# A change to a kernel

A Trainium2 kernel in raw Bass. Each change is traced through the code before it is run; then its result is given, and at the end why.

## The inputs

From the reference program:

~~~python
kernel_name = 'mk_hybrid_d1_jaxref_r8_65fd55'
~~~

The reference program's inputs, by name, type and shape:

~~~text
L0_attn_a_x: float32 [4, 1024, 128]
L0_attn_a_conv_w: float32 [128, 1, 4]
L0_attn_a_conv_b: float32 [128]
L0_attn_a_qk_w: float32 [256, 128]
L0_attn_a_v_w: float32 [256, 128]
L0_attn_a_g_w: float32 [256, 128]
L0_attn_a_g_b: float32 [256]
L0_attn_a_o_w: float32 [128, 256]
L0_attn_a_ln_g: float32 [128]
L0_attn_a_ln_b: float32 [128]
L0_attn_a_freqs: float32 [16, 16]
L0_attn_a_gamma: float32 [16, 1, 1]
L0_attn_b_Wq: float32 [128, 128]
L0_attn_b_Wk: float32 [128, 128]
L0_attn_b_Wv: float32 [128, 128]
L0_attn_b_Wo: float32 [128, 128]
L0_ffn_wqkv: float32 [2, 128, 1536]
L0_ffn_q_scale: float32 [2, 64]
L0_ffn_k_scale: float32 [2, 64]
L0_ffn_wo: float32 [2, 512, 128]
L0_ffn_ln_g: float32 [2, 128]
L0_ffn_ln_b: float32 [2, 128]
L0_ffn_w1: float32 [2, 128, 682]
L0_ffn_b1: float32 [2, 682]
L0_ffn_w2: float32 [2, 341, 128]
L0_ffn_b2: float32 [2, 128]
~~~

## The kernel

This version passes the check below. Parts that the changes do not touch are left out, as marked.

~~~python
import math
from contextlib import ExitStack
import concourse.bass as bass
from concourse import mybir
P = 128
NB, T = 4, 1024
NT = T // P
PAD = 4
EPS = 1e-5
F32 = mybir.dt.float32
F32R = mybir.dt.float32r
BF16 = mybir.dt.bfloat16
# ... lines 13 to 15 left out
DEPTH = 2
NH, DH = 8, 64
INNER = NH * DH
NPAIR = NH // 2
WIN = 64
WK = P + WIN
HID_DIM = P * 4 * 2 // 3
NHC = 3
HC = -(-HID_DIM // NHC)
# ... lines 25 to 29 left out
CT = 2
TABLES = 1 + 10 * CT + 1
BH, BD = 16, 8
BG = 4
NG = NB * BH // BG
PARTS = 2
TERMS = PARTS * PARTS * BD
NPAR, NPR = 2, 2
HROWS = P // NPAR
OFFSETS = HROWS - PARTS
VCOLS = 32
RING = 3
# ... lines 42 to 47 stand in the diff
    def at(self, g, k):
        return g * self.per + (self.credit + k)
def allocators(nc, ctx, prefix):
    def sb(name, shape, dt=F32):
        return ctx.enter_context(nc.sbuf_tensor(prefix + name, shape, dt))
    def ps(name, shape, dt=F32):
        return ctx.enter_context(nc.psum_tensor(prefix + name, shape, dt))
    def sem(name):
        return nc.alloc_semaphore(prefix + name)
    return sb, ps, sem
class Norm:
    def __init__(self, sem, keep, chunks, banks, dst, rs, sq):
        self.keep, self.chunks, self.banks = keep, chunks, banks
# ... lines 61 to 65 left out
        self.s_ln = sem("n_ln")
# ... lines 67 to 109 left out
def ffn_stage(nc, d, keep, stage):
    X, ident, identb = keep["X"], keep["ident"], keep["identb"]
    with nc.cleanup_on_exit(), ExitStack() as ctx:
        sb, ps, sem = allocators(nc, ctx, f"ffn{stage}_")
# ... lines 114 to 116 left out
        Wo = sb("Wo", [P, DEPTH, NPAIR, P])
# ... lines 118 to 120 left out
        COLS = sb("COLS", [P, DEPTH, 3])
        QS = sb("QS", [P, DEPTH, 2, DH])
# ... lines 123 to 131 left out
        QK = sb("QK", [P, 2, 2, NPAIR, P])
# ... lines 133 to 139 left out
        PB = sb("PB", [P, 2, 2, NPAIR, P])
        PT = sb("PT", [P, 2, NPAIR, P])
        OT = sb("OT", [P, 2, NPAIR, NB, P])
        H2, SQ2, RS, HN = (sb(name, [P, NB * P]) for name in ("H2", "SQ2", "RS", "HN"))
        G = sb("G", [HC, NHC, NB * P])
        AG = sb("AG", [HC, NHC, NB * P])
        w0_ps, w1_ps, s_ps, m_ps = (ps(n, [P, 2, 512]) for n in ("w0", "w1", "s", "m"))
        nsq, nrs = [SQ2, H2], [RS, HN]
        s_set, s_qkv, s_qkv1, s_mlp_w, s_wo, s_w2, s_bias, s_folded, s_w1, s_rope, s_rope1, s_scaled, s_zero = (
            sem(n) for n in ("set", "qkv", "qkv1", "mlp_w", "wo", "w2", "bias", "folded", "w1", "rope", "rope1",
                             "rope_scaled", "zero"))
        n_centred, n_squared, n_var, n_ln, n_rstd, n_out = (
            sem(n) for n in ("n_centred", "n_squared", "n_var", "n_ln", "n_rstd", "n_out"))
# ... lines 153 to 156 left out
        turned, qt, kt, v_mm, v_read = (sem(n) for n in ("turned", "qt", "kt", "v_mm", "v_read"))
        scores, negmax, probs, rden, normed = (
            sem(n) for n in ("scores", "negmax", "probs", "rden", "normed"))
        p_turned, pt, o, ot = (sem(n) for n in ("p_turned", "pt", "o", "ot"))
        gate_mm, value_mm, wo_mm, centre_mm, mean_mm, w2_mm = (
            sem(n) for n in ("gate_mm", "value_mm", "wo_mm", "centre_mm", "mean_mm", "w2_mm"))
# ... lines 163 to 168 left out
        def real(x):
            return 0 <= x < TILES
        def place(x):
            return x // (NT * NB), x // NB % NT, x % NB
        def mlp_at(i, phase):
# ... lines 174 to 177 left out
            at, lag = ahead[phase]
            if phase == "w2" and g - lag == LAST - 1:
                at = 2
            return g - lag if k == at and 0 <= g - lag < DEPTH * NT else None
        def mlp_bank(g, half, j):
            if g == LAST:
                bank = {(1, 0): w0_ps[0:HC, 0, :], (1, 1): w0_ps[0:HC, 1, :], (1, 2): w1_ps[0:HC, 0, :],
# ... lines 185 to 190 stand in the diff
            return b, low, high
        def centre_bank(t):
# ... lines 193 to 201 left out
        def _(sp):
# ... lines 203 to 206 left out
            def shifted_input(g):
                l, t = g // NT, g % NT
                if g == 0:
                    sp.wait_ge(s_set, 2)
# ... lines 211 to 256 left out
        def _(pe):
# ... lines 258 to 350 left out
            def attend(x):
                l, t, b = place(x)
                g = x // NB
                pe.wait_ge(pt, x + 1)
                pe.wait_ge(s_voff[b], 16 * (2 * g + 1))
                pe.wait_ge(kt, min(x + 3, TILES))
                if x >= 1:
                    pe.wait_ge(ot, x)
                for p in range(NPAIR):
                    for w in range(2):
                        for e in range(2):
                            head = slice((2 * p + e) * DH, (2 * p + e + 1) * DH)
                            values = Vcur[:, g % 2, b, head] if w else Voff[:, b, head]
                            last = pe.matmul(w1_ps[e * DH:(e + 1) * DH, 1, p * P + w * WIN:p * P + (w + 1) * WIN], values,
                                             PT[:, e, p, w * WIN:(w + 1) * WIN], start=True, stop=True)
                last.then_inc(o, 1)
# ... lines 367 to 375 left out
            for i in STEPS:
                g = mlp_at(i, "value1")
                if g is not None and g < LAST:
                    pe.wait_ge(gelu, 3 * g + 3)
                    hidden(g, 0, 1)
                if real(i + 2):
# ... lines 382 to 388 stand in the diff
                    pe.wait_ge(gelu, 3 * g + 2)
                    hidden(g, 1, 2)
                if real(i + 2):
                    project_v(i + 2)
                g = mlp_at(i, "value0")
# ... lines 394 to 399 stand in the diff
                    fold_bias()
                if norm_at(i) is not None:
                    norm_mean(norm_at(i))
                g = mlp_at(i, "w2")
                if g is not None:
# ... lines 405 to 409 left out
                    for j in range(NHC):
                        last = pe.matmul(m_ps[:, 1, :], W2[:, g // NT, j, :], AG[:, j, :], start=(j == 0),
                                         stop=(j == NHC - 1))
                    last.then_inc(w2_mm, 1)
                g = mlp_at(i, "centre")
                if g is not None:
                    pe.wait_ge(u, g + 1)
                    pe.wait_ge(s_h2[g % 2], 32 * (g // 2 + 1))
                    pe.matmul(m_ps[:, 0, :], keep["centre"][:, :], H2[:, :], start=True, stop=True).then_inc(centre_mm, 1)
# ... lines 419 to 469 left out
        def _(act):
# ... lines 471 to 476 left out
            def norm_rstd(t):
# ... lines 478 to 480 left out
                act.activation(nrs[t % 2][:, :], mean_bank(t), ACT.Ln, bias=keep["eps"][:, :]).then_inc(n_ln, 1)
                act.wait_ge(n_ln, t + 1)
# ... lines 483 to 488 left out
            def exps(x, e):
# ... lines 490 to 494 left out
                for p in range(NPAIR):
                    last = act.activation(PB[:, x % 2, e, p, :], s_ps[:, e, p * P:(p + 1) * P], ACT.Exp,
# ... lines 497 to 502 stand in the diff
            norm_rstd(1)
            norm_square(2)
            norm_rstd(2)
            for i in STEPS:
                g = mlp_at(i, "gate2")
                if g is not None:
# ... lines 509 to 512 left out
                    for n, j in enumerate((1, 0, 2)):
                        act.wait_ge(gate_mm, 3 * g + n + 1)
                        act.activation(G[:, j, :], mlp_bank(g, 1, j), ACT.Gelu,
                                       bias=B1[:, g // NT, 1, j:j + 1]).then_inc(gelu, 1)
                    act.preload_act_table_set("natural_log_exp_and_others")
                g = mlp_at(i - 1, "mean")
                if g is not None:
# ... lines 520 to 522 left out
                    act.activation(RS[:, :], m_ps[:, 1, :], ACT.Ln, bias=keep["eps"][:, :]).then_inc(lnvar, 1)
                    act.wait_ge(lnvar, g + 1)
                    act.activation(RS[:, :], RS[:, :], ACT.Exp, scale=-0.5).then_inc(rstd, 1)
                if real(i + 2):
                    x = i + 2
                    act.wait_ge(roped, x + 1)
                    if x >= 1:
# ... lines 530 to 543 stand in the diff
                    if x >= NB:
                        act.wait_ge(s_voff[x % NB], 16 * (2 * (x // NB) - 1))
# ... lines 546 to 551 stand in the diff
                    if g >= 1:
                        act.wait_ge(mean_mm, g)
                    act.activation(SQ2[:, :], m_ps[:, 0, :], ACT.Square).then_inc(sq2, 1)
                if norm_at(i) is not None:
                    norm_square(norm_at(i))
                if real(i):
                    exps(i, 0)
                    exps(i, 1)
                if real(i + 1):
                    x = i + 1
                    act.wait_ge(turned, 2 * x + 1)
                    if x >= 2:
                        act.wait_ge(scores, x - 1)
# ... lines 565 to 571 left out
        def _(dve):
            dve.memset(Y[:, :, 0:PAD], 0.0).then_inc(s_set, 1)
# ... lines 574 to 744 left out
def attn_a_stage(nc, d, keep):
    X, ident = keep["X"], keep["ident"]
    with nc.cleanup_on_exit(), ExitStack() as ctx:
        sb, ps, sem = allocators(nc, ctx, "attn_a_")
        XIN = sb("XIN", [P, NB, T])
        XN = sb("XN", [P, NB, PAD + T])
        Wq, Wv, Wg = sb("Wq", [P, CT, P]), sb("Wv", [P, CT, P]), sb("Wg", [P, CT, P])
        Wo, WoT, Woc = sb("Wo", [P, CT, P]), sb("WoT", [P, CT, P]), sb("Woc", [P, CT, P])
# ... lines 753 to 766 left out
        OUT = sb("OUT", [P, 2, CT, T])
# ... lines 768 to 771 left out
        XC = XIN
# ... lines 773 to 777 left out
        s_set, s_gp, s_tab, s_turns, s_trig, s_sin = (sem(n) for n in ("set", "gp", "tab", "turns", "trig", "sin"))
# ... lines 779 to 781 left out
        xt, xe, n_centred, n_squared, n_var, n_ln, n_rstd, n_out = (
            sem(n) for n in ("xt", "xe", "n_centred", "n_squared", "n_var", "n_ln", "n_rstd", "n_out"))
        wo_turned, wo_copied, wo_mm, wo_folded = (sem(n) for n in ("wo_turned", "wo_copied", "wo_mm", "wo_folded"))
# ... lines 785 to 787 left out
        kcos, v_mm, av, avg, summed, out_ready = (sem(n) for n in ("kcos", "v_mm", "av", "avg", "summed", "out_ready"))
# ... lines 789 to 1200 left out
def wait(eng, sem, value):
    if not isinstance(value, int) or value > 0:
        eng.wait_ge(sem, value)
def attn_b_stage(nc, d, keep):
    X = keep["X"]
    with nc.cleanup_on_exit(), ExitStack() as ctx:
        sb, ps, sem = allocators(nc, ctx, "attn_b_")
        XN = sb("XN", [P, NB, T])
        XE = sb("XE", [P, T])
        W = sb("W", [P, 4, P])
        Wv, Wo = sb("Wv", [P, P]), sb("Wo", [P, P])
# ... lines 1212 to 1215 left out
        VB = sb("VB", [P, NG, NT, BG, BD])
        VQ = sb("VQ", [P, 2, BG, NT, VCOLS])
        QS = sb("QS", [P, RING, NPR, T], F32R)
        KS = sb("KS", [P, RING, NPR, T], F32R)
        NX = sb("NX", [P, 2, 3, NPAR, NPR, 4])
# ... lines 1221 to 1235 stand in the diff
        n_centred, n_squared, n_var, n_ln, n_rstd, n_out = (sem("n_centred"), sem("n_squared"), sem("n_var"), sem("n_ln"),
                                                            sem("n_rstd"), sem("n_out"))
        ab_mm, v_mm, v_copied = sem("ab_mm"), sem("v_mm"), sem("v_copied")
# ... lines 1239 to 1242 left out
        FIRST_ROWS = BG * BD
        s_load = [sem(f"load{i}") for i in range(RING)]
        s_rows = [sem(f"rows{i}") for i in range(2)]
        s_back = [[sem(f"back{half}_{i}") for i in range(2)] for half in range(2)]
        s1_mm, s1_read, maxima, parts = sem("s1_mm"), sem("s1_read"), sem("maxima"), sem("parts")
        s2_mm, probs, pv, vq = sem("s2_mm"), sem("probs"), sem("pv"), sem("vq")
        o_read = [sem("o_read0"), sem("o_read1")]
# ... lines 1250 to 1256 stand in the diff
        def max_units(slot):
            i = MAX_TILES[slot]
            if i == 0:
                return [(par, P, [(0, 0, pr) for pr in range(NPR)] + [(4, 1, pr) for pr in range(NPR)])
                        for par in range(NPAR)]
            units = []
            for c in range(1 if i <= 4 else 2):
                packed = (i, c) in ((1, 0), (5, 1))
                width = min(512, (i + 1) * P - c * 512)
# ... lines 1266 to 1279 stand in the diff
        for n in range(-2, NG + 1):
            for slot in range(NT):
                m = max_group(n, slot)
                units = range(0 if m is None else len(max_units(slot)))
                for u in units[:1]:
                    s1_at[m, slot, u] = len(s1_at)
                if slot == TURN_SLOT and 0 <= n + 1 < NG:
# ... lines 1287 to 1306 stand in the diff
            return TA[:, w, :], TB[:, w, :]
        def rows_of(n, g):
            return slice(n % 4 * 32 + g * BD, n % 4 * 32 + (g + 1) * BD)
        def first_units():
            return sum(len(max_units(slot)) for slot in range(NT))
# ... lines 1312 to 1315 left out
        def _(sp):
# ... lines 1317 to 1320 left out
            sp.dma_start(Wv[:, :], d["WvT"]).then_inc(s_w, 16)
            sp.dma_start(causal[:, :, :, :], d["causal"]).then_inc(s_w, 16)
            sp.dma_start(Wo[:, :], d["WoT"]).then_inc(s_w, 16)
            def store_parts(b, w):
                sp.wait_ge(lower, 2 * b + w + 1)
                lo = 0 if b else FIRST_ROWS
                sp.dma_start(qk_dram[w][:, b * P + lo:(b + 1) * P, :].rearrange("a c t -> c a t"),
                             RP[lo:P, w, :, :].bitcast(F32)).then_inc(s_parts_out[w], 16)
# ... lines 1329 to 1367 left out
            def rows(m):
                sp.wait_ge(s1_read, s1_at["turn", m] + 1)
                for par in range(NPAR):
                    for a in range(PARTS):
                        at = par * HROWS + OFFSETS + a
                        of = (a * NPAR + par) * NPR * NT
                        sp.dma_start(QS[at:at + 1, m % RING, :, :].rearrange("a q t -> a (q t)").bitcast(F32),
                                     MT[of:of + NPR * NT, m % 2, :]).then_inc(s_rows[m % 2], 16)
# ... lines 1376 to 1385 left out
            for n in range(NG):
# ... lines 1387 to 1391 left out
                if n + 1 < NG:
                    rows(n + 1)
# ... lines 1394 to 1400 stand in the diff
                        store_parts(2, w)
                    store_out(0, 0)
            store_out(NG - 1, 1)
        @block.tensor
        def _(pe):
            def centre(c):
                if c >= 2:
                    pe.wait_ge(n_out, c - 1)
                pe.matmul(s1_ps[c % 2][:, :], keep["centre"][:, :], X[:, c * 512:(c + 1) * 512], start=True, stop=True)\
                  .then_inc(n_centred, 1)
            def mean(c):
# ... lines 1412 to 1418 stand in the diff
                    pe.wait_ge((s_wq, s_wk)[w], 16 * 4)
# ... lines 1420 to 1426 left out
                elif b:
# ... lines 1428 to 1439 stand in the diff
                for i in range(2):
# ... lines 1441 to 1455 stand in the diff
                mean(c)
# ... lines 1457 to 1472 left out
            def mask(at, par, kind, half, n, first):
                rows = rows_for(par, HROWS)
                pe.matmul(at, causal[rows, kind, half, 0:P],
                          causal[rows, kind, half:half + 1, P:P + HROWS].broadcast_to([HROWS, n, HROWS]), start=first,
                          stop=True, skip_group_check=True)
# ... lines 1478 to 1486 stand in the diff
                    at = bank[:, 0:n * width].rearrange("p (q w) -> p q w", q=n)
                    for half in range(2):
                        lo = width - P + half * HROWS
                        mask(at[:, :, lo:lo + HROWS], par, 0, half, n, half == 0)
                rows = rows_for(par, OFFSETS)
                for q, (i, c, pr) in enumerate(segments):
                    last = pe.matmul(bank[:, q * width:(q + 1) * width], QS[rows, m % RING, pr, i * P:(i + 1) * P],
                                     KS[rows, m % RING, pr, c * 512:c * 512 + width], start=not diagonal, stop=True,
                                     skip_group_check=True)
# ... lines 1496 to 1518 stand in the diff
                            at = bank[par].rearrange("p (q w) -> p q w", q=pack)[:, :, h * HROWS:(h + 1) * HROWS]
                            mask(at, par, 1, h, pack, h == 0)
# ... lines 1521 to 1593 stand in the diff
                            output_unit(b, half)
                return first
            first = 0
            for n in range(-2, NG + 1):
                first = step(n, first)
        @block.scalar
        def _(act):
            act.preload_act_table_set("natural_log_exp_and_others")
            def square(c):
# ... lines 1603 to 1605 left out
                act.activation(n_sq[:, c % 2, :], s1_ps[c % 2][:, :], ACT.Square).then_inc(n_squared, 1)
            def rstd(c):
# ... lines 1608 to 1614 stand in the diff
                act.wait_ge(rsum, 2 * b + w + 1)
                wait(act, s_parts_out[w], 16 * b)
                if b == 1:
                    act.wait_ge(s_first_rows, 16 * 2)
# ... lines 1619 to 1636 stand in the diff
            for c in range(2):
# ... lines 1638 to 1651 left out
            copy_values(0)
# ... lines 1653 to 1660 stand in the diff
            act.wait_ge(n_out, NCH)
            def inverse(b, half):
                cols = slice(half * 512, (half + 1) * 512)
                for i in range(2):
                    act.wait_ge(s_back[half][i], 32 * BG * (2 * b + 2))
                act.activation(DA[:, b % 2, cols], DA[:, b % 2, cols], ACT.Ln).then_inc(s_lden, 1)
# ... lines 1667 to 1707 stand in the diff
            act.wait_ge(s1_mm, s1_at["out", NB - 3, 1] + 1)
            for g in range(BG):
                act.dma_start(OA[rows_of(NG - 1, g), (NB - 1) % 2, 512:], OS[32 * g:32 * g + BD, (NG - 1) % 2, 512:])\
                   .then_inc(s_back[1][(NG - 1) % 2], 16)
# ... lines 1712 to 1714 left out
        def _(dve):
            def normed(c):
                dve.wait_ge(n_rstd, c + 1)
                dve.tensor_tensor(xn_half(c), s1_ps[c % 2][:, :], n_rs[:, c % 2, :], ALU.mult).then_inc(n_out, 1)
            def turn(b, w, i, h):
                half = slice(h * 512, (h + 1) * 512)
                dve.wait_ge(ab_mm, 8 * b + 4 * w + (2 * h + i if b else 2 * i + h) + 1)
                wait(dve, lower, (w + 1) * b)
# ... lines 1723 to 1749 left out
            def max_unit(m, slot, u):
                k = s1_at[m, slot, u]
                par, width, segments = max_units(slot)[u]
                n = len(segments)
                i, c, pr = segments[0]
# ... lines 1755 to 1761 stand in the diff
                    at = NX[:, m % 2, 2 if c else i // 4, par, pr:pr + n, i % 4]
                    bank = bank.rearrange("p (q w) -> p q w", q=n)
                dve.tensor_reduce(at, bank, AX_X, ALU.max, negate=True).then_inc(s1_read, 1)
            def maximum(m):
                i = m % 2
                dve.wait_ge(s1_read, last_max(m) + 1)
                nx = lambda c: NX[:, i, c, :, :, :].rearrange("p r q t -> p (r q t)")
                dve.tensor_tensor(nx(1), nx(1), nx(2), ALU.min).then_inc(maxima, 1)
            def turn_unit(m):
                k = s1_at["turn", m]
# ... lines 1772 to 1778 stand in the diff
                dve.tensor_tensor(OA[:, b % 2, cols], OA[:, b % 2, cols], DA[:, b % 2, cols], ALU.mult)\
                   .then_inc(s_scaled, 1)
            def output_unit(b, half):
# ... lines 1782 to 1788 stand in the diff
                    m = max_group(n, slot)
                    scores = range(0 if m is None else len(max_units(slot)))
                    for u in scores[:1]:
                        max_unit(m, slot, u)
                    if slot == TURN_SLOT and 0 <= n + 1 < NG:
# ... lines 1794 to 1808 left out
            dve.wait_ge(s1_read, len(s1_at))
        @block.gpsimd
        def _(pool):
# ... lines 1812 to 1821 left out
            pool.memset(VQ[:, :, :, :, BD:2 * BD], 1.0).then_inc(s_set, 1)
            pool.wait_ge(s_set, SETS)
            def add(b, w, a, c):
                pool.tensor_tensor(a, a, c, ALU.add).then_inc(rsum, 1)
            def turn_and_add(b, w):
                k = 4 * (b - 2) + 2 * w
                a, c = work_buffers(b, w)
                for i, at in enumerate((a, c)):
                    pool.wait_ge(held, k + i + 1)
                    pool.tensor_tensor(at, at, rope[:, 2 * w + i, :], ALU.mult).then_inc(rotated, 1)
# ... lines 1832 to 1840 left out
                    remainder(b, w)
# ... lines 1842 to 1848 stand in the diff
                i = m % 2
# ... lines 1850 to 1856 left out
                pool.wait_ge(parts, PARTS * m + 1)
                pool.tensor_tensor(part(1), nm, part(0).bitcast(F32), ALU.subtract).then_inc(parts, 1)
            for w in range(2):
                pool.wait_ge(turned, 8 + 4 * w + 4)
                add(1, w, *work_buffers(1, w))
# ... lines 1862 to 1870 stand in the diff
            values(1)
# ... lines 1872 to 1876 left out
            values(2)
            offsets(2)
# ... lines 1879 to 1892 stand in the diff
        sb, ps, sem = allocators(nc, ctx, "out_")
        O = sb("O", [P, NB * NT, P])
        bank = [ps(f"bank{i}", [P, 512]) for i in range(4)]
# ... lines 1896 to 1899 left out
        def _(pe):
            for n in range(N):
                if n >= 4:
                    pe.wait_ge(s_copied, n - 3)
                for i in range(4):
                    at = (4 * n + i) * P
                    last = pe.transpose(bank[n % 4][:, i * P:(i + 1) * P], X[:, at:at + P], ident[:, :])
                last.then_inc(s_turned, 1)
# ... lines 1908 to 1925 left out
        sb = lambda name, shape, dt=F32: ctx.enter_context(nc.sbuf_tensor(name, shape, dt))
        keep = {"X": sb("X", [P, NB * T]), "ident": sb("ident", [P, P]), "identb": sb("identb", [P, P], BF16),
                "mean": sb("mean", [P, P]), "centre": sb("centre", [P, P]), "eps": sb("eps", [P, 1])}
# ... lines 1929 to 1937 left out
    low, high, cut = m[..., 0:HROWS], m[..., HROWS:P], m[..., P:]
# ... lines 1939 to 1947 left out
    cut[0, 1, 0] = -3e38
# ... lines 1949 to 1962 left out
    half = np.arange(0, DH, 2, dtype=np.float32)
# ... lines 1964 to 2045 left out
~~~

## The check

Each version is built for the chip and then run in the instruction-level simulator with its race detector on. The run must end, and the outputs must be finite and agree with the reference within bounds. A version can fail by a data race, a semaphore race, a deadlock, NaN or inf, wrong values, a read of memory that it has not written, or a refusal by the build. The simulator fills memory that was never written with NaN and refuses most reads of bytes that still belong to an earlier tile.

## Change 1, to the kernel above

~~~diff
--- before.py
+++ after.py
@@ -42,6 +42,10 @@
 MAX_TILES = (4, 7, 6, 5, 3, 2, 1, 0)
 MAX_SPLIT = 4
 TURN_SLOT = 5
+PIECES_OF = [(0, j) for j in range(4)] + [(1, j) for j in range(8)]
+NPIECE = len(PIECES_OF)
+PRING, PLAG = 4, 2
+S1_BANKS = 3
 class Count:
     def __init__(self, sem, per, credit=0):
         self.sem, self.per, self.credit = sem, per, credit
@@ -185,6 +189,8 @@
                         (0, 0): w1_ps[0:HC, 1, :], (0, 1): s_ps[0:HC, 0, :], (0, 2): s_ps[0:HC, 1, :]}
                 return bank[half, j]
             return m_ps[0:HC, {(1, 0): 0, (1, 1): 1, (1, 2): 0, (0, 0): 1, (0, 1): 0, (0, 2): 1}[half, j], :]
+        def values_first(i):
+            return i % NB == 0 or not real(i + 2)
         def keys(x, w):
             l, t, b = place(x)
             low, high = t % 2, 2 + (t if w else t - 1) % 2
@@ -382,7 +388,7 @@
                     project_qk(i + 2)
                 if norm_at(i) is not None:
                     norm_centre(norm_at(i))
-                if real(i - 2):
+                if real(i - 2) and values_first(i):
                     attend(i - 2)
                 g = mlp_at(i, "gate2")
                 if g is not None and g < LAST:
@@ -394,6 +400,8 @@
                 if g is not None and g < LAST:
                     pe.wait_ge(hid, 3 * g + 1)
                     hidden(g, 0, 0)
+                if real(i - 2) and not values_first(i):
+                    attend(i - 2)
                 if real(i):
                     score(i)
                 if i == -1:
@@ -497,6 +505,13 @@
                                           bias=NM[:, x % 2, e, p:p + 1],
                                           accum_out=DEN[:, x % 2, e, p:p + 1])
                 last.then_inc(probs, 1)
+            def attended(x):
+                g, b = x // NB, x % NB
+                act.wait_ge(o, x + 1)
+                if g >= 2:
+                    act.wait_ge(wo_mm, g - 1)
+                act.activation(OT[:, g % 2, :, b, :], w1_ps[:, 1, :].rearrange("p (q c) -> p q c", c=P), ACT.Copy)\
+                   .then_inc(ot, 1)
             norm_square(0)
             norm_square(1)
             norm_rstd(0)
@@ -530,14 +545,8 @@
                         act.wait_ge(sumsq, x)
                     act.activation(SQ[:, :, :, :].rearrange("p c h e -> p c (h e)"), w0_ps[:, :, :], ACT.Square)\
                        .then_inc(squared, 1)
-                if real(i - 2):
-                    x = i - 2
-                    g, b = x // NB, x % NB
-                    act.wait_ge(o, x + 1)
-                    if g >= 2:
-                        act.wait_ge(wo_mm, g - 1)
-                    act.activation(OT[:, g % 2, :, b, :], w1_ps[:, 1, :].rearrange("p (q c) -> p q c", c=P), ACT.Copy)\
-                       .then_inc(ot, 1)
+                if real(i - 2) and values_first(i):
+                    attended(i - 2)
                 if real(i + 2):
                     x = i + 2
                     act.wait_ge(v_mm, x + 1)
@@ -546,6 +555,8 @@
                     if x >= 2 * NB:
                         act.wait_ge(o, x - 2 * NB + 1)
                     act.activation(Vcur[:, x // NB % 2, x % NB, :], w1_ps[:, 0, :], ACT.Copy).then_inc(v_read, 1)
+                if real(i - 2) and not values_first(i):
+                    attended(i - 2)
                 g = mlp_at(i, "centre")
                 if g is not None:
                     act.wait_ge(centre_mm, g + 1)
@@ -1221,15 +1232,15 @@
         NP = sb("NP", [P, 2, PARTS, NPAR * NPR, 2, 4], F32R)
         zeros = sb("zeros", [P, BG, 4])
         MT = sb("MT", [PARTS * BG * NT, 2, P])
-        PT = sb("PT", [P, 2, BG, T])
+        PT = sb("PT", [P, PRING, BG, 512])
         OS = sb("OS", [P, 2, T])
         OA, DA = rope[:, 0:2, :], rope[:, 2:4, :]
-        s1_ps = [ps(f"s1_{i}", [P, 512]) for i in range(2)]
-        o_ps = [ps(f"o_{i}", [P, 512]) for i in range(2)]
+        s1_ps = [ps(f"s1_{i}", [P, 512]) for i in range(S1_BANKS)]
+        o_ps = ps("o", [P, 512])
         s2_ps = [ps(f"s2_{i}", [P, 1024]) for i in range(2)]
         qk_dram = nc.dram_tensor("attn_b_qk_parts", (2, PARTS, NB * P, T), F32, kind="Internal").ap()
-        n_sq = PT[:, 0, 0, :].rearrange("p (a t) -> p a t", a=2)
-        n_rs = PT[:, 0, 1, :].rearrange("p (a t) -> p a t", a=2)
+        n_sq, n_rs = PT[:, 0, 0:2, :], PT[:, 0, 2:4, :]
+        var_ps = [o_ps, s1_ps[2]]
         xn_half = half_columns(XN)
         NCH = NB * T // 512
         s_wq, s_wk, s_w, s_set, vq_set = sem("wq"), sem("wk"), sem("w"), sem("set"), sem("vq_set")
@@ -1250,7 +1261,7 @@
         s_lden, s_rden, s_scaled, s_masked = sem("lden"), sem("rden"), sem("scaled"), sem("masked")
         SELECTS = 3
         SETS, LOADS, ROWS, WLOADS = 2 + 2 * NPAR, 2 * NPAR * PARTS, NPAR * PARTS, 3
-        PIECES = 9
+        PIECES = 10
         def max_group(n, slot):
             m = n + 1 if slot < MAX_SPLIT else n + 2
             return m if 0 <= m < NG else None
@@ -1266,14 +1277,17 @@
                 for group in ([range(NPR)] if packed else [[pr] for pr in range(NPR)]):
                     units += [(par, width, [(i, c, pr) for pr in group]) for par in range(NPAR)]
             return units
-        def exp_units(j):
-            units = []
-            for half in range(j // 4, 2):
-                n = NPR if piece(j, half)[1] - piece(j, half)[0] <= 256 else 1
-                units += [(half, pr, n) for pr in range(0, NPR, n)]
-            return units
-        def piece(j, half):
+        def piece(s):
+            half, j = PIECES_OF[s]
             return max(j * P, half * 512), (half + 1) * 512
+        def width(s):
+            return piece(s)[1] - piece(s)[0]
+        def diagonal(s):
+            half, j = PIECES_OF[s]
+            return half == j // 4
+        def exp_units(s):
+            n = NPR if width(s) <= 256 else 1
+            return [(pr, n) for pr in range(0, NPR, n)]
         def final_step(b):
             return min(4 * b + 5, NG)
         s1_at, s2_at, pv_at = {}, {}, {}
@@ -1287,20 +1301,20 @@
                     s1_at["turn", n + 1] = len(s1_at)
                 for u in units[1:]:
                     s1_at[m, slot, u] = len(s1_at)
-                if 0 <= n < NG:
-                    for u in range(len(exp_units(slot))):
-                        s2_at[n, slot, u] = len(s2_at)
-                    for half in range(slot // 4, 2):
-                        pv_at[n, slot, half] = len(pv_at)
+            for s in range(NPIECE if 0 <= n < NG else 0):
+                for u in range(len(exp_units(s))):
+                    s2_at[n, s, u] = len(s2_at)
+                pv_at[n, s] = len(pv_at)
             for b in range(NB):
                 if n == final_step(b):
                     for half in range(2):
                         s1_at["out", b, half] = len(s1_at)
+        diagonals = [s for s in range(NPIECE) if diagonal(s)]
         def last_max(m):
             slot = MAX_SPLIT - 1
             return s1_at[m, slot, len(max_units(slot)) - 1]
-        def last_exp(n, j, half=1):
-            return max(s2_at[n, j, u] for u, unit in enumerate(exp_units(j)) if unit[0] <= half)
+        def last_exp(n, s):
+            return s2_at[n, s, len(exp_units(s)) - 1]
         def work_buffers(b, w):
             if b == 2:
                 return ((XN[:, 0, :], XN[:, 1, :]), (XE[:, :], XN[:, 2, :]))[w]
@@ -1394,7 +1408,7 @@
                 if n >= 1:
                     store_out(n, 0)
                 if n + RING < NG:
-                    sp.wait_ge(s2_mm, last_exp(n, NT - 1) + 1)
+                    sp.wait_ge(s2_mm, last_exp(n, NPIECE - 1) + 1)
                     load(n + RING)
                 if n == 0:
                     for w in range(2):
@@ -1412,7 +1426,7 @@
                 pe.wait_ge(n_squared, c + 1)
                 if c >= 2:
                     pe.wait_ge(n_ln, c - 1)
-                pe.matmul(o_ps[c % 2][:, :], keep["mean"][:, :], n_sq[:, c % 2, :], start=True, stop=True)\
+                pe.matmul(var_ps[c % 2][:, :], keep["mean"][:, :], n_sq[:, c % 2, :], start=True, stop=True)\
                   .then_inc(n_var, 1)
             def product(b, w, i, h):
                 if (i, h) == (0, 0):
@@ -1428,12 +1442,13 @@
                     pe.wait_ge(held, 4 * (b - 2) + 2 * (w - 1) + i + 1)
                 pe.matmul(s2_ps[i][:, h * 512:(h + 1) * 512], W[:, 2 * w + i, :], XN[:, b, h * 512:(h + 1) * 512],
                           start=True, stop=True).then_inc(ab_mm, 1)
-            def value_product(b):
+            def value_product(b, half):
                 pe.wait_ge(s_w, 16 * WLOADS)
                 pe.wait_ge(n_ln, NCH)
-                wait(pe, v_copied, 2 * b)
-                for t in range(NT):
-                    last = pe.matmul(o_ps[t // 4][:, t % 4 * P:(t % 4 + 1) * P], XN[:, b, t * P:(t + 1) * P], Wv[:, :],
+                wait(pe, v_copied, 2 * b + half)
+                for i in range(4):
+                    t = 4 * half + i
+                    last = pe.matmul(o_ps[:, i * P:(i + 1) * P], XN[:, b, t * P:(t + 1) * P], Wv[:, :],
                                      start=True, stop=True)
                 last.then_inc(v_mm, 1)
             def projections(w):
@@ -1441,15 +1456,15 @@
                     for h in range(2):
                         product(0, w, i, h)
             def projection_piece(k):
-                if k < 2:
-                    value_product(k)
+                if k < 4:
+                    value_product(*divmod(k, 2))
                     return
-                b, k = divmod(k - 2, PIECES)
+                b, k = divmod(k - 4, PIECES)
                 b += 2
                 if k < 8:
                     product(b, k // 4, k // 2 % 2, k % 2)
                 else:
-                    value_product(b)
+                    value_product(b, k - 8)
             for c in range(2):
                 centre(c)
             for c in range(2):
@@ -1478,9 +1493,9 @@
             def max_unit(m, slot, u):
                 k = s1_at[m, slot, u]
                 par, width, segments = max_units(slot)[u]
-                bank = s1_ps[k % 2]
+                bank = s1_ps[k % S1_BANKS]
                 n = len(segments)
-                wait(pe, s1_read, k - 1)
+                wait(pe, s1_read, k + 1 - S1_BANKS)
                 i, c, _ = segments[0]
                 diagonal = c * 512 + width == (i + 1) * P
                 if diagonal:
@@ -1496,23 +1511,24 @@
                 last.then_inc(s1_mm, 1)
             def turn_unit(m):
                 k = s1_at["turn", m]
-                pe.wait_ge(s1_read, k - 1)
+                pe.wait_ge(s1_read, k + 1 - S1_BANKS)
                 pe.wait_ge(parts, PARTS * (m + 1))
-                pe.matmul(s1_ps[k % 2][0:PARTS * BG * NT, 0:P],
+                pe.matmul(s1_ps[k % S1_BANKS][0:PARTS * BG * NT, 0:P],
                           NP[:, m % 2, :, :, :, :].rearrange("p a g h i -> p (a g h i)").bitcast(F32),
                           keep["ident"][:, :], start=True, stop=True).then_inc(s1_mm, 1)
-            def exp_unit(n, j, u):
-                k = s2_at[n, j, u]
-                half, first, pack = exp_units(j)[u]
-                lo, hi = piece(j, half)
-                width = hi - lo
+            def exp_unit(n, s, u):
+                k = s2_at[n, s, u]
+                half, j = PIECES_OF[s]
+                first, pack = exp_units(s)[u]
+                lo, hi = piece(s)
+                w = hi - lo
                 wait(pe, probs, k - 1)
-                if (n, j, u) == (0, 0, 0):
+                if (n, s, u) == (0, 0, 0):
                     pe.wait_ge(held, 4 * (NB - 2))
-                if (j, u) == (0, 0):
+                if (s, u) == (0, 0):
                     pe.wait_ge(s_rows[n % 2], 16 * ROWS * (n // 2 + 1))
-                bank = [s2_ps[k % 2][:, par * 512:par * 512 + pack * width] for par in range(NPAR)]
-                masked = n < SELECTS and half == j // 4
+                bank = [s2_ps[k % 2][:, par * 512:par * 512 + pack * w] for par in range(NPAR)]
+                masked = n < SELECTS and diagonal(s)
                 if masked:
                     for h in range(2):
                         for par in range(NPAR):
@@ -1521,73 +1537,81 @@
                 for q in range(pack):
                     for par in range(NPAR):
                         rows = rows_for(par, HROWS)
-                        last = pe.matmul(bank[par][:, q * width:(q + 1) * width],
+                        last = pe.matmul(bank[par][:, q * w:(q + 1) * w],
                                          KS[rows, n % RING, first + q, j * P:(j + 1) * P],
                                          QS[rows, n % RING, first + q, lo:hi], start=not masked and q == 0, stop=True,
                                          skip_group_check=True)
                 last.then_inc(s2_mm, 1)
-            def value_block(n, j, half):
-                if (n, j) == (0, 0):
+            def value_block(n, s):
+                half, j = PIECES_OF[s]
+                if (n, s) == (0, 0):
                     pe.wait_ge(v_copied, 2 * NB)
+                if s == 0:
+                    pe.wait_ge(vq, n + 1)
                 if j == 0:
-                    wait(pe, o_read[half], n)
-                    pe.wait_ge(vq, n + 1)
-                pe.wait_ge(probs, last_exp(n, j, half) + 1)
-                if n >= SELECTS:
-                    pe.wait_ge(s_masked, NT * (n - SELECTS) + j + 1)
-                lo, hi = piece(j, half)
+                    wait(pe, o_read[1 - half], n + half)
+                pe.wait_ge(probs, last_exp(n, s) + 1)
+                if n >= SELECTS and diagonal(s):
+                    pe.wait_ge(s_masked, len(diagonals) * (n - SELECTS) + diagonals.index(s) + 1)
+                lo, hi = piece(s)
                 for g in range(BG):
-                    last = pe.matmul(o_ps[half][VCOLS * g:VCOLS * (g + 1), lo - half * 512:512], VQ[:, n % 2, g, j, :],
-                                     PT[:, j % 2, g, lo - j * P:hi - j * P], start=(j == 0),
+                    last = pe.matmul(o_ps[VCOLS * g:VCOLS * (g + 1), lo - half * 512:512], VQ[:, n % 2, g, j, :],
+                                     PT[:, (n * NPIECE + s) % PRING, g, 0:hi - lo], start=(j == 0),
                                      stop=(j == 4 * half + 3), skip_group_check=True)
                 last.then_inc(pv, 1)
             def output_unit(b, half):
                 k = s1_at["out", b, half]
-                wait(pe, s1_read, k - 1)
+                wait(pe, s1_read, k + 1 - S1_BANKS)
                 pe.wait_ge(s_scaled, 2 * b + half + 1)
-                pe.matmul(s1_ps[k % 2][:, :], Wo[:, :], OA[:, b % 2, half * 512:(half + 1) * 512],
+                pe.matmul(s1_ps[k % S1_BANKS][:, :], Wo[:, :], OA[:, b % 2, half * 512:(half + 1) * 512],
                           start=True, stop=True).then_inc(s1_mm, 1)
             FIRST = first_units() - NT
+            def begin_maxima(m, slot, u):
+                if u == 0 and slot == MAX_SPLIT:
+                    if m == 0:
+                        pe.wait_ge(s_set, SETS)
+                    pe.wait_ge(s_load[m % RING], 16 * LOADS * (m // RING + 1))
+            def score_columns(slot, u):
+                return max_units(slot)[u][1] * len(max_units(slot)[u][2])
+            def exp_columns(s, u):
+                return NPAR * width(s) * exp_units(s)[u][1]
+            ALL_SCORES = sum(score_columns(slot, u) for slot in range(NT) for u in range(len(max_units(slot))))
+            ALL_EXPS = sum(exp_columns(s, u) for s in range(NPIECE) for u in range(len(exp_units(s))))
             def step(n, first):
-                for slot in range(NT):
-                    m = max_group(n, slot)
-                    scores = [] if m is None else max_units(slot)
-                    if m == 0 and slot == MAX_SPLIT:
-                        pe.wait_ge(s_set, SETS)
-                    if m is not None and slot == MAX_SPLIT:
-                        pe.wait_ge(s_load[m % RING], 16 * LOADS * (m // RING + 1))
-                    exps = range(len(exp_units(slot)) if 0 <= n < NG else 0)
-                    v, j = (n, slot - 1) if slot else (n - 1, NT - 1)
-                    halves = list(range(j // 4, 2)) if 0 <= v < NG else []
-                    pieces, done = len(exps) + len(halves), 0
-                    def some_maxima(done):
-                        for u in range(len(scores) * done // pieces, len(scores) * (done + 1) // pieces):
-                            max_unit(m, slot, u)
-                        return done + 1
-                    for u in exps:
-                        exp_unit(n, slot, u)
-                        done = some_maxima(done)
-                        if slot == TURN_SLOT and u == 0 and n + 1 < NG:
-                            turn_unit(n + 1)
-                        if len(halves) == 2 and u == len(exps) // 2 - 1:
-                            value_block(v, j, halves[0])
-                            done = some_maxima(done)
-                        if halves and u == len(exps) - 1:
-                            value_block(v, j, halves[-1])
-                            done = some_maxima(done)
-                    if not exps:
-                        for u in range(len(scores))[:1]:
-                            max_unit(m, slot, u)
-                        if slot == TURN_SLOT and n == -1:
+                scores = [(slot, u) for slot in range(NT) for u in range(len(max_units(slot)))]
+                done = columns = exps = 0
+                for s in range(NPIECE if 0 <= n < NG else 0):
+                    at = n * NPIECE + s - PLAG
+                    if at >= 0:
+                        value_block(*divmod(at, NPIECE))
+                    for u in range(len(exp_units(s))):
+                        exp_unit(n, s, u)
+                        exps += exp_columns(s, u)
+                        while done < len(scores) and columns * ALL_EXPS < exps * ALL_SCORES:
+                            slot, v = scores[done]
+                            m = max_group(n, slot)
+                            if m is not None:
+                                begin_maxima(m, slot, v)
+                                max_unit(m, slot, v)
+                            if (slot, v) == (TURN_SLOT, 0) and n + 1 < NG:
+                                turn_unit(n + 1)
+                            columns += score_columns(slot, v)
+                            done += 1
+                if n < 0:
+                    for slot, v in scores:
+                        m = max_group(n, slot)
+                        if m is not None:
+                            begin_maxima(m, slot, v)
+                            max_unit(m, slot, v)
+                        if (slot, v) == (TURN_SLOT, 0) and n == -1:
                             turn_unit(0)
-                        for u in range(len(scores))[1:]:
-                            max_unit(m, slot, u)
-                            if m == 0:
-                                before, first = first, first + 1
-                                for k in range((2 * PIECES + 2) * before // FIRST, (2 * PIECES + 2) * first // FIRST):
-                                    projection_piece(k)
-                        for half in halves:
-                            value_block(v, j, half)
+                        if m == 0 and v:
+                            before, first = first, first + 1
+                            for k in range((2 * PIECES + 4) * before // FIRST, (2 * PIECES + 4) * first // FIRST):
+                                projection_piece(k)
+                if n == NG:
+                    for s in range(NPIECE - PLAG, NPIECE):
+                        value_block(NG - 1, s)
                 for b in range(NB):
                     if n == final_step(b):
                         for half in range(2):
@@ -1608,7 +1632,7 @@
                 act.wait_ge(n_var, c + 1)
                 if c >= 2:
                     act.wait_ge(n_out, c - 1)
-                act.activation(n_rs[:, c % 2, :], o_ps[c % 2][:, :], ACT.Ln, bias=keep["eps"][:, :]).then_inc(n_ln, 1)
+                act.activation(n_rs[:, c % 2, :], var_ps[c % 2][:, :], ACT.Ln, bias=keep["eps"][:, :]).then_inc(n_ln, 1)
                 act.wait_ge(n_ln, c + 1)
                 act.activation(n_rs[:, c % 2, :], n_rs[:, c % 2, :], ACT.Exp, scale=-0.5).then_inc(n_rstd, 1)
             def first_part(b, w):
@@ -1619,18 +1643,18 @@
                 act.activation(RP[:, w, 0, :], work_buffers(b, w)[0], ACT.Copy).then_inc(upper, 1)
             def hold(b, w):
                 if b == 2:
-                    act.wait_ge(v_mm, 2 + w)
+                    act.wait_ge(v_mm, 2 * (2 + w))
                 else:
                     act.wait_ge(lower, 2 + w + 1)
                 for i in range(2):
                     act.wait_ge(ab_mm, 8 * b + 4 * w + 2 * i + 2)
                     act.activation(work_buffers(b, w)[i], s2_ps[i][:, :], ACT.Copy).then_inc(held, 1)
             def copy_values(b):
-                act.wait_ge(v_mm, b + 1)
                 for half in range(2):
+                    act.wait_ge(v_mm, 2 * b + half + 1)
                     act.activation(VB[:, 4 * b:4 * b + 4, 4 * half:4 * half + 4, :, :]
                                    .rearrange("p g t h e -> p t g (h e)"),
-                                   o_ps[half][:, :].rearrange("p (t g x) -> p t g x", t=4, g=BH // BG), ACT.Copy)\
+                                   o_ps[:, :].rearrange("p (t g x) -> p t g x", t=4, g=BH // BG), ACT.Copy)\
                        .then_inc(v_copied, 1)
             for c in range(2):
                 square(c)
@@ -1653,8 +1677,8 @@
             first_part(1, 1)
             copy_values(1)
             hold(2, 0)
+            copy_values(2)
             hold(2, 1)
-            copy_values(2)
             for w in range(2):
                 hold(3, w)
             copy_values(3)
@@ -1667,41 +1691,40 @@
                 act.wait_ge(s_lden, 2 * b + half + 1)
                 act.activation(DA[:, b % 2, cols], DA[:, b % 2, cols], ACT.Exp, scale=-1.0).then_inc(s_rden, 1)
             def copy_out(n, half):
-                act.wait_ge(pv, pv_at[n, 4 * half + 3, half] + 1)
+                act.wait_ge(pv, pv_at[n, (3, NPIECE - 1)[half]] + 1)
                 if n >= 2:
                     act.wait_ge(s_back[half][n % 2], 32 * BG * (n // 2))
-                act.activation(OS[:, n % 2, half * 512:(half + 1) * 512], o_ps[half][:, :], ACT.Copy)\
+                act.activation(OS[:, n % 2, half * 512:(half + 1) * 512], o_ps[:, :], ACT.Copy)\
                    .then_inc(o_read[half], 1)
-            def exp_unit(n, j, u):
-                k = s2_at[n, j, u]
-                half, first, pack = exp_units(j)[u]
-                lo, hi = piece(j, half)
-                width = hi - lo
+            def exp_unit(n, s, u):
+                k = s2_at[n, s, u]
+                first, pack = exp_units(s)[u]
+                w = width(s)
+                at = n * NPIECE + s
                 act.wait_ge(s2_mm, k + 1)
-                if u == 0 and (n, j) >= (0, 2):
-                    v, i = (n, j - 2) if j >= 2 else (n - 1, j + 6)
-                    act.wait_ge(pv, pv_at[v, i, 1] + 1)
-                bank = s2_ps[k % 2][:, :].rearrange("p (r x) -> p r x", r=NPAR)[:, :, 0:pack * width]
-                out = PT[:, j % 2, NPAR * first:NPAR * (first + pack), lo - j * P:hi - j * P]
+                if u == 0 and at >= PRING:
+                    act.wait_ge(pv, pv_at[divmod(at - PRING, NPIECE)] + 1)
+                bank = s2_ps[k % 2][:, :].rearrange("p (r x) -> p r x", r=NPAR)[:, :, 0:pack * w]
+                out = PT[:, at % PRING, NPAR * first:NPAR * (first + pack), 0:w]
                 if pack > 1:
                     bank = bank.rearrange("p r (q w) -> p r q w", q=pack)
                     out = out.rearrange("p (q r) w -> p r q w", r=NPAR)
                 act.activation(out, bank, ACT.Exp).then_inc(probs, 1)
             for n in range(NG):
-                for j in range(NT):
-                    for u in range(len(exp_units(j))):
-                        exp_unit(n, j, u)
-                        if (j, u) == (1, 0) and n >= 1:
+                for s in range(NPIECE):
+                    for u in range(len(exp_units(s))):
+                        exp_unit(n, s, u)
+                        if (s, u) == (PLAG - 1, 0) and n >= 1:
                             copy_out(n - 1, 1)
-                        if (n, j, u) == (0, 1, 1):
+                        if (n, s, u) == (0, 1, 1):
                             for w in range(2):
                                 first_part(2, w)
-                        if (n, j, u) == (1, 5, 0):
+                        if (n, s, u) == (1, 7, 0):
                             for w in range(2):
                                 first_part(3, w)
-                        if n % 4 == 1 and n > 1 and j in (2, 3) and u == 0:
-                            inverse(n // 4 - 1, j - 2)
-                        if (j, u) == (5, 0):
+                        if n % 4 == 1 and n > 1 and s in (6, 7) and u == 0:
+                            inverse(n // 4 - 1, s - 6)
+                        if (s, u) == (3 + PLAG, 0):
                             copy_out(n, 0)
             copy_out(NG - 1, 1)
             act.wait_ge(o_read[1], NG)
@@ -1755,7 +1778,7 @@
                 dve.wait_ge(s1_mm, k + 1)
                 if m >= 2 and (slot, u) == (MAX_SPLIT, 0):
                     dve.wait_ge(parts, PARTS * (m - 1))
-                bank = s1_ps[k % 2][:, 0:n * width]
+                bank = s1_ps[k % S1_BANKS][:, 0:n * width]
                 if i == 0:
                     at, bank = NX[:, m % 2, 0:3:2, par, :, 0], bank.rearrange("p (c q w) -> p c q w", c=2, q=NPR)
                 else:
@@ -1772,7 +1795,7 @@
                 dve.wait_ge(s1_mm, k + 1)
                 if m >= 2:
                     dve.wait_ge(s_rows[m % 2], 16 * (m // 2))
-                dve.tensor_copy(MT[:, m % 2, :], s1_ps[k % 2][0:PARTS * BG * NT, 0:P]).then_inc(s1_read, 1)
+                dve.tensor_copy(MT[:, m % 2, :], s1_ps[k % S1_BANKS][0:PARTS * BG * NT, 0:P]).then_inc(s1_read, 1)
             def scale(b, half):
                 cols = slice(half * 512, (half + 1) * 512)
                 dve.wait_ge(s_rden, 2 * b + half + 1)
@@ -1782,7 +1805,7 @@
                 k = s1_at["out", b, half]
                 dve.wait_ge(s1_mm, k + 1)
                 x = X[:, b * T + half * 512:b * T + (half + 1) * 512]
-                dve.tensor_tensor(x, s1_ps[k % 2][:, :], x, ALU.add).then_inc(s1_read, 1)
+                dve.tensor_tensor(x, s1_ps[k % S1_BANKS][:, :], x, ALU.add).then_inc(s1_read, 1)
             for n in range(-2, NG + 1):
                 closing = [b for b in range(NB - 1) if n == final_step(b)]
                 for slot in range(NT):
@@ -1842,7 +1865,7 @@
             def values(m):
                 pool.wait_ge(v_copied, 2 * (m // 4 + 1))
                 if m >= 2:
-                    pool.wait_ge(pv, pv_at[m - 2, NT - 1, 1] + 1)
+                    pool.wait_ge(pv, pv_at[m - 2, NPIECE - 1] + 1)
                 pool.tensor_copy(VQ[:, m % 2, :, :, 0:BD].rearrange("p h t e -> p t h e"), VB[:, m, :, :, :])\
                     .then_inc(vq, 1)
             def offsets(m):
@@ -1862,9 +1885,9 @@
             parts_of(1)
             turn_and_add(2, 0)
             values(0)
-            def select_future(n, j):
-                pool.wait_ge(probs, last_exp(n, j) + 1)
-                at = PT[:, j % 2, :, 0:P]
+            def select_future(n, s):
+                pool.wait_ge(probs, last_exp(n, s) + 1)
+                at = PT[:, (n * NPIECE + s) % PRING, :, 0:P]
                 pool.affine_select(at, at, [[0, BG], [1, P]], ALU.is_ge, 0.0, base=0, channel_multiplier=-1)\
                     .then_inc(s_masked, 1)
             offsets(0)
@@ -1879,14 +1902,12 @@
             parts_of(3)
             values(3)
             offsets(3)
-            values(4)
             for n in range(SELECTS, NG):
-                for j in range(NT):
-                    select_future(n, j)
-                    if j == MAX_SPLIT - 1 and n + 1 < NG:
+                for s in diagonals:
+                    select_future(n, s)
+                    if s == 3 and n + 1 < NG:
+                        values(n + 1)
                         offsets(n + 1)
-                if n + 2 < NG:
-                    values(n + 2)
 def output_stage(nc, out, keep):
     X, ident = keep["X"], keep["ident"]
     with nc.cleanup_on_exit(), ExitStack() as ctx:
~~~

### Trace

1. Hunks in order.
- Constants: PIECES_OF has 12 entries (half 0 with j 0..3, half 1 with j 0..7); PRING=4, PLAG=2, S1_BANKS=3.
- ffn: `values_first`. PE `attend(i - 2)` and the ACT copy of w1_ps bank 1 into OT may move later within step i.
- attn_b memory: PT becomes [P,4,4,512], o_ps becomes one bank, s1_ps three, with new `var_ps`, n_sq and n_rs.
- Tables: `piece(s)`, `width`, `diagonal`, `exp_units(s)`, s2_at, pv_at, last_exp. PIECES becomes 10.
- SP: load waits on `last_exp(n, NPIECE - 1)`.
- PE: mean, value_product per half, bank index k % 3, exp_unit, value_block, step.
- ACT: hold, copy_values, copy_out, exp_unit and the places of first_part and inverse.
- DVE: k % 3. Pool: values, select_future and the closing loop.

2. Space. PT was 2\*4\*1024 floats and is now 4\*4\*512, so SBUF does not grow. PSUM holds 3 + 1 + 2\*2 = 8 banks, which is exactly the eight.

3. ffn order, step i with i%4≠0 and real(i+2). PE now runs gate2, project_v(i+2), value0, attend(i-2), score(i). ACT copies Vcur (`act.wait_ge(v_mm, x + 1)`), then runs `attended`, so both queues keep the same order. The Vcur copy waits on `o` at x-2\*NB+1 = i-5, which is long past. Vcur is read from w1_ps bank 0 and attend writes bank 1, so the banks differ. attend still waits `ot` x, raised in step i-1. The g == LAST banks in w1_ps are untouched by the move if that work lies in the steps where i+2 is unreal, which keep the old order; the lines of mlp_at are left out. DVE's `hid` lines are left out as well, and nothing printed makes them depend on `o`.

4. Does `var_ps[1] = s1_ps[2]` meet max_unit k=2 too early? That unit has `wait(pe, s1_read, k + 1 - S1_BANKS)` = 0, so no wait. It comes before the first value_product, since 24\*1//30 = 0 pieces follow the first counted unit, so `n_ln, NCH` has not yet been waited for. Before it stand only s_set, s_load[0] and lines left out. Unit k=1 writes s1_ps[1], which DVE `normed(7)` reads, also without its own wait. The check of the earlier version therefore requires n_out 8 to be ordered before k=1. normed(7) waits n_rstd 8, and ACT raises that only after `act.wait_ge(n_ln, c + 1)` for c=7. So the Ln read of s1_ps[2] precedes normed(7), and k=2 follows k=1 on PE. This closes by that chain, though its first link is unseen. mean(c) also waits n_ln c-1, which covers reuse of each var bank.

5. One o_ps bank during projections. PE pieces are: values b=0 (two), values b=1 (two), then for b=2 and b=3 eight products and two value halves; 4+20=24 over FIRST = 38-8 = 30 units. value_product(b,half) waits v_copied 2b+half and ACT waits v_mm 2b+half+1, a strict alternation.
- Piece 3 (b=1, half 1) needs v_copied 3, which on ACT follows first_part(1,1). That part needs rsum 4, s_parts_out[1] 16 and s_first_rows. Their producers are partly left out; nothing printed ties them to the later max units.
- value_product(2,1) needs v_copied 5. ACT runs hold(2,0), then copy_values(2), then hold(2,1). In the former order hold(2,1) waiting v_mm 6 would have blocked that copy; moving `copy_values(2)` ahead removes the cycle.
- hold(2,0) overwrites XN 0 and 1 after v_mm 4, and hold(2,1) overwrites XN 2 after v_mm 6. Both are after the last reads.
- product(3,0) may need held 4, which hold(2,1) raises without b=3. value_product(3,1) needs v_copied 7, after hold(3,1), whose products PE has issued already.

6. PT ring. Slot is (12n+s)%4 = s%4. ACT at index at>=4 waits pv of at-4; PE issues value_block(at-4) at position at-2. For at=4 that is value_block(0) at s=2, before exp_unit(4). value_block(at-2) waits probs of its last unit, already issued two pieces back. No cycle, and no overwrite before the read. At n=NG the blocks s=10 and 11 of the last group run.

7. The single output bank. value_block(n,0) waits o_read[1] >= n; value_block(n,4) waits o_read[0] >= n+1. ACT copies half 0 after exp(n,5,0), waiting pv[n,3], which PE issued before exp(n,5,0). PE needs it at s=6. Half 1 of n-1 is copied after exp(n,1,0), with pv[n-1,11] issued at s=1, and needed at s=2. Each half's j=0 covers columns 0..511 with start=True in its own quadrant per g, so the `has_written` bits are cleared before accumulation, as the Trainium skill's PSUM page describes.

8. s1 order and reuse. Table order is unit 0, turn, the rest of the slot; the new step issues the same order, including turn_unit(0) at n=-1. Unit k waits s1_read k-2, so unit k-3 has been read. Score columns total 18432 and exp columns 4\*4608 = 18432, so the loop ends with all 38 units issued.

9. Do the moved ACT waits block? At (1,7,0) first_part(3,w) needs the pool's rsum, possibly behind offsets(2), which needs slots 0..3 (12800 columns). While ACT stands there PE can still issue exp(7,1) and exp(8,0), reaching 4\*3584 = 14336. That is past 12800, so it closes. inverse half 0 follows exp(n,6,0), half 1 exp(n,7,0). Before these PE has issued 9216 and 11264 columns, i.e. seven units of slot 2 and three units of slot 3. With three banks, DVE having finished slot 2 suffices for both. Where DVE calls `scale` is left out; a call for half 0 right after slot 1 would hang, any after slot 2 would not.

10. Pool for n>=3. Diagonals are s 0,1,2,3,8,9,10,11; s_masked needs 8(n-3)+index+1, matching pool order. After s=3 pool runs values(n+1), waiting pv[n-1,11] (issued at s=1), then offsets(n+1), needing slot 3 maxima. PE needs mask s=8 only at its s=10, after 4224/4608 of the columns, and turn_unit(n+1) falls in s=8. Neither needs a later select. values(4) at n=3 is in time for group 4.

11. Shapes and names. Unpacked exp output is [P,2,w] on both sides; packed widths 256 and 128 come as r,q. Diagonal pieces start at column j\*P, so 0:P in the slot is the diagonal block. The values 0:hi-lo match lo-half\*512:512. The local `width` and `diagonal` in max_unit shadow only there. (0,1,1) exists since piece 1 has two units.

12. Weighing. No certain fault was found. The riskiest new access is max_unit k=2 on s1_ps[2] after the Ln of c=7, closed by n_rstd feeding n_out. What remains is the unseen place of DVE's `scale` and the unseen producers for first_part(1,1), either of which would give a hang. The forecast is a pass.

Verdict before the run: it passes the check (chance of passing: 80 in 100).

### Result

The version passed the check. It also gave the right result on a Trainium2 chip.

## Why change 1 passed

A near version deadlocked:

~~~text
DeadlockException: Deadlock detected!
simulate(): machine quiescent with 45 timeline(s) still parked — deadlock:
  core 0 I-11202: parked on SemWait { wait: SyncWait { sync_type: semaphore, id: 133, ant_name: Some("attn_b_s1_read"), wait_mode: sem_ge_imm, wait_value: Some(44), wait_reg: None }, receive_overhead_ns: 0 }
  core 0 I-12001: parked on SemWait { wait: SyncWait { sync_type: semaphore, id: 113, ant_name: Some("attn_b_v_copied"), wait_mode: sem_ge_imm, wait_value: Some(5), wait_reg: None }, receive_overhead_ns: 29 }
[cut]
~~~

From that version to this one:

~~~diff
--- before.py
+++ after.py
@@ -1678,6 +1678,6 @@
             copy_values(1)
             hold(2, 0)
+            copy_values(2)
             hold(2, 1)
-            copy_values(2)
             for w in range(2):
                 hold(3, w)
~~~

Most at risk was the single output bank in the projections. `value_product(b, half)` now waits `v_copied` 2b + half, so the second half of b = 2 cannot be written before ACT has copied the first: v_copied 5. `hold(2, 1)` in turn waits `act.wait_ge(v_mm, 2 * (2 + w))`, that is 6, which only that second half raises. ACT runs its instructions in order, so the copy must precede the hold. The line that keeps it right is `copy_values(2)` between `hold(2, 0)` and `hold(2, 1)`. It asks only v_mm 5 for its first half.

The near version had the copy after `hold(2, 1)`. PE then waits for v_copied 5, ACT for v_mm 6, and each increment lies behind the other wait. The message shows I-12001 parked on `attn_b_v_copied` 5, likely `value_product(2, 1)`. I-11202, parked on `attn_b_s1_read` 44, is likely SP's `rows(0)`: `s1_at["turn", 0]` counts to 43, a unit PE never reached. The ACT wait is not in the printed part of the message.

The rule comes from the code and the message: in-order queues may not wait on one another in a circle. The chip run also gave the right result.

The trace in hindsight. Step 5 decided it: "value_product(2,1) needs v_copied 5", with the moved copy removing the cycle; the near version's message carries exactly that 5. Recounted: 24 pieces over 30 units, 18432 columns on both sides, 12800 for slots 0 to 3, 14336 in step 9, eight PSUM banks. Step 3 rests on unseen lines for `mlp_at` and `hid`, step 4 on the unseen first link to n_out 8, step 5 on the unseen producers for `first_part(1, 1)`, step 9 on DVE's unseen `scale` call. The pass settles these for the simulator: no race was reported at s1_ps[2], and neither feared hang occurred. The chip run gave right values too. Step 12 named s1_ps[2] as riskiest, although the near version failed at step 5's place.

To carry over. When two buffers become one and a whole-block count becomes a per-half count, list the in-order queue of the consumer and check that the copy freeing the first half stands before any wait on the second half's increment.
